# A change to a kernel

A Trainium2 kernel in raw Bass. Each change is traced through the code before it is run; then its result is given, and at the end why.

## The inputs

From the reference program:

~~~python
kernel_name = 'mk_sandwich_d4_jaxref_r8_18dee2'
~~~

The reference program's inputs, by name, type and shape:

~~~text
L0_attn_x: float32 [8, 256, 128]
L0_attn_qkv_w: float32 [128, 384]
L0_attn_qkv_b: float32 [384]
L0_attn_out_w: float32 [128, 128]
L0_attn_out_b: float32 [128]
L0_ffn_sg: float32 [352, 128]
L0_ffn_su: float32 [352, 128]
L0_ffn_sd: float32 [128, 352]
L0_ffn_rg: float32 [7, 352, 128]
L0_ffn_ru: float32 [7, 352, 128]
L0_ffn_rd: float32 [7, 128, 352]
L0_ffn_wr: float32 [7, 128]
L0_ffn_rb: float32 [7]
L1_attn_w_qkv: float32 [128, 384]
L1_attn_w_out: float32 [128, 128]
L1_attn_b_out: float32 [128]
L1_ffn_Wp1: float32 [128, 128]
L1_ffn_bp1: float32 [128]
L1_ffn_Wp2: float32 [128, 8]
L1_ffn_bp2: float32 [8]
L1_ffn_W1: float32 [8, 128, 256]
L1_ffn_b1: float32 [8, 256]
L1_ffn_W2: float32 [8, 256, 128]
L1_ffn_b2: float32 [8, 128]
L1_ffn_Wo: float32 [128, 128]
L1_ffn_bo: float32 [128]
L2_attn_Wq: float32 [128, 1024]
L2_attn_Wk: float32 [128, 256]
L2_attn_Wv: float32 [128, 256]
L2_attn_Wpost: float32 [1024, 128]
L2_ffn_Wp1: float32 [128, 128]
L2_ffn_bp1: float32 [128]
L2_ffn_Wp2: float32 [128, 8]
L2_ffn_bp2: float32 [8]
L2_ffn_W1: float32 [8, 128, 256]
L2_ffn_b1: float32 [8, 256]
L2_ffn_W2: float32 [8, 256, 128]
L2_ffn_b2: float32 [8, 128]
L2_ffn_Wo: float32 [128, 128]
L2_ffn_bo: float32 [128]
L3_attn_Wq: float32 [128, 128]
L3_attn_Wk: float32 [128, 128]
L3_attn_Wv: float32 [128, 128]
L3_attn_Wo: float32 [128, 128]
L3_ffn_centroid: float32 [8, 128]
L3_ffn_Wg: float32 [8, 128, 342]
L3_ffn_bg: float32 [8, 342]
L3_ffn_W1: float32 [8, 128, 342]
L3_ffn_b1: float32 [8, 342]
L3_ffn_W2: float32 [8, 342, 128]
L3_ffn_b2: float32 [8, 128]
~~~

## The kernel

This version passes the check below. Parts that the changes do not touch are left out, as marked.

~~~python
from contextlib import ExitStack
import numpy as np
import concourse.bass as bass
from concourse import mybir
F32 = mybir.dt.float32
F32R = mybir.dt.float32r
U32 = mybir.dt.uint32
BF16 = mybir.dt.bfloat16
ALU = mybir.AluOpType
ACT = mybir.ActivationFunctionType
AX = mybir.AxisListType.X
P = 128
SEQS = 8
SEQ = 256
T = SEQ // P
TILES = SEQS * T
NH = 16
NG = 4
HG = NH // NG
EPS = 1e-5
MASKED = -1e30
BANK = 512
D8 = 8
D64 = 64
# ... lines 25 to 32 left out
class Signal:
    def __init__(self, sem, per):
        self.sem, self.per = sem, per
    def credit(self, eng):
        eng.sem_inc(self.sem, DEPTH * self.per)
    def at(self, i, c, back=0):
        assert 1 <= c <= self.per and 0 <= back <= DEPTH
        return i * self.per + ((DEPTH - back) * self.per + c)
def own_wait(eng, sem):
    eng.sem_inc(sem, 1)
class Chain:
    def __init__(self, sem, per):
        self.sem, self.sig, self.per, self.n = sem, Signal(sem, per), per, 0
    def begin(self, i):
        self.i, self.n = i, 0
    def next(self):
        self.n += 1
        return self.sem
    def so_far(self):
        return self.sig.at(self.i, self.n)
    def end(self):
        assert self.n == self.per, f"{self.n} signals, not {self.per}"
def merge(*parts):
    parts = list(parts)
    while parts:
        for part in list(parts):
            if next(part, "end") == "end":
                parts.remove(part)
def skip(n):
    for _ in range(n):
        yield
def issue(part):
    for _ in part:
        pass
def pipeline(eng, front, back):
    issue(front(0, 0))
    with eng.Fori(0, (SEQS - 2) // 2) as t:
        merge(back(t * 2, 0), front(t * 2 + 1, 1))
# ... lines 71 to 76 stand in the diff
        self.sems = []
        ctx.callback(self.release)
        self.dve_waited, self.sp_waited = self.sem("dve_waited"), self.sem("sp_waited")
        self.ps = ctx.enter_context(nc.psum_tensor(f"{name}_banks", [P, 8, BANK], F32))
    def sb(self, name, shape, dt=F32):
        return self.ctx.enter_context(self.nc.sbuf_tensor(f"{self.name}_{name}", shape, dt))
    def sem(self, name):
        self.sems.append(self.nc.alloc_semaphore(name=f"{self.name}_{name}"))
        return self.sems[-1]
# ... lines 86 to 88 left out
    def sig(self, name, per):
        return Signal(self.sem(name), per)
class Norm:
# ... lines 92 to 100 left out
    CHAIN = 2
    def moments(self, nc, dve, chain, src):
        for j in range(self.n):
            last = nc.vector.bn_stats(self.stats[:, j, :], src(j))
        last.then_inc(chain.next(), 1)
        dve.wait_ge(chain.sem, chain.so_far())
# ... lines 107 to 109 left out
        last.then_inc(chain.next(), 1)
        dve.wait_ge(chain.sem, chain.so_far())
        nc.vector.tensor_scalar(self.var[:, :], self.mean_var[:, :, 1], EPS, None, ALU.add).then_inc(
# ... lines 113 to 120 left out
def add_normed(nc, dve, chain, norm, i, x, tile0, f):
    dve.wait_ge(norm.rstd_ready.sem, norm.rstd_ready.at(i, 1))
    for j in range(norm.n):
        last = norm.apply(nc, j, f[:, j, :], f[:, j, :])
    last.then_inc(chain.next(), 1)
    dve.wait_ge(chain.sem, chain.so_far())
    for j in range(norm.n):
        last = nc.vector.tensor_tensor(x[:, tile0 + j, :], x[:, tile0 + j, :], f[:, j, :], ALU.add)
    last.then_inc(chain.next(), 1)
def attention8(nc, g, layer, blob):
    causal, rope = layer == 0, layer == 1
    FILLS = 3 if causal else 4
    SCALE = float(D8) ** -0.5
    DV = D8 + 1
    COLS = 32
    x = g.x
    with ExitStack() as ctx:
        st = Stage(nc, ctx, f"a{layer}")
        ps = st.ps
        n_w = blob.shape[1]
        w = st.sb("w", [P, n_w])
        at, off = {}, 0
# ... lines 143 to 161 left out
        V = [st.sb(f"V{k}", [P, T, NH, COLS]) for k in range(2)]
        raw = [st.sb(f"raw{k}", [P, SEQ]) for k in range(2)]
        pick = st.sb("pick", [P, HG * DV])
        rowmax = st.sb("rowmax", [P, T, NH])
        mrow = [[st.sb(f"mrow{k}{j}", [NG, SEQ], F32R) for j in range(NG)] for k in range(2)]
        probs = [st.sb(f"probs{k}", [P, FILLS, BANK]) for k in range(2)]
        recip = st.sb("recip", [P, T, NH])
        cx = st.sb("cx", [P, T, P])
        cxT = st.sb("cxT", [P, SEQ])
# ... lines 171 to 174 left out
        y_ready, yT_ps, yT_ready = st.sig("y_ready", 1), st.sig("yT_ps", 1), st.sig("yT_ready", 1)
        qk_ps, qk_ready = st.sig("qk_ps", 1), st.sig("qk_ready", 1)
        hi_ready, lo_ready = st.sig("hi_ready", 1), st.sig("lo_ready", 1)
        v_ps, v_ready = st.sig("v_ps", 1), st.sig("v_ready", 1)
        stack_ps, stack_ready = st.sig("stack_ps", 4), st.sig("stack_ready", 4)
        score_ps, rowmax_ready = st.sig("score_ps", NG * FILLS), st.sig("rowmax_ready", NG * FILLS)
        max_ps, mrow_ready = st.sig("max_ps", NG), st.sig("mrow_ready", NG)
        mrow_placed = [st.sem(f"mrow_placed{j}") for j in range(NG)]
        sT_ps, exp_done = st.sig("sT_ps", NG * FILLS), st.sig("exp_done", NG * FILLS)
        pv_done, raw_ready, picked = st.sig("pv_done", NG), st.sig("raw_ready", NG), st.sig("picked", NG)
        cx_ready = st.sig("cx_ready", 1)
        cxT_ps, cxT_ready = st.sig("cxT_ps", 1), st.sig("cxT_ready", 1)
        out_ps, f_ready = st.sig("out_ps", 1), st.sig("f_ready", 1)
        front_chain = Chain(st.sem("dve_front"), Norm.CHAIN + (2 if rope else 0))
        back_chain = Chain(st.sem("dve_back"), Norm.CHAIN + 3)
        Q_HI, Q_LO, K_HI, K_LO = (4 * k for k in range(4))
        HEAD = 6
# ... lines 192 to 194 left out
        def _(sp):
# ... lines 196 to 200 left out
            def front(i, p):
                yield from skip(HEAD + FILLS + 2)
                for j in range(NG):
                    sp.wait_ge(mrow_ready.sem, mrow_ready.at(i, j + 1))
                    sp.dma_start(QT[p][32 * j + ROWS:32 * j + ROWS + 1, :, :].bitcast(F32),
                                 mrow[p][j][:, :].bitcast(F32)).then_inc(
                        mrow_placed[j], 16)
                    yield from skip(FILLS)
# ... lines 209 to 213 left out
            def front(i, p):
                norm_in.power(nc, pool, i, g.minus_half)
                yield
            def back(i, p):
                yield from skip(GROUPS + 2)
                norm_out.power(nc, pool, i, g.minus_half)
                yield
# ... lines 221 to 342 left out
            def to_sbuf(i, m):
                act.wait_ge(pv_done.sem, pv_done.at(i, m + 1))
                if m < 2:
                    act.wait_ge(picked.sem, picked.at(i, m + 3, 1))
                else:
                    act.wait_ge(picked.sem, picked.at(i, m - 1))
                nc.scalar.activation(raw[m % 2][:, :], ps[:, 6, 0:SEQ], ACT.Copy).then_inc(raw_ready.sem, 1)
# ... lines 350 to 523 left out
def load_experts(nc, g, layer, src_gu, src_down, w):
    width = F_EXP[layer]
    last_rows = width - (FC - 1) * P
    with ExitStack() as ctx:
        st = Stage(nc, ctx, f"w{layer}")
# ... lines 529 to 543 left out
        def _(sp):
# ... lines 545 to 552 left out
        def _(act):
# ... lines 554 to 561 left out
        def _(dve):
# ... lines 563 to 573 left out
def experts(nc, g, layer, blob, w):
# ... lines 575 to 582 left out
    with ExitStack() as ctx:
        st = Stage(nc, ctx, f"m{layer}")
        ps = st.ps
        wb = st.sb("w", [P, blob.shape[1]])
        at = columns(wb, MOE[layer])
# ... lines 588 to 620 left out
        y_ready, yT_ps, yT_ready = st.sig("y_ready", 1), st.sig("yT_ps", 1), st.sig("yT_ready", 1)
# ... lines 622 to 628 left out
        accT_ready, f_ps, f_ready = st.sig("accT_ready", 1), st.sig("f_ps", 1), st.sig("f_ready", 1)
        front_chain = Chain(st.sem("dve_front"), Norm.CHAIN + (9 if by_distance else 9))
        back_chain = Chain(st.sem("dve_back"), Norm.CHAIN + 2)
        block = ctx.enter_context(nc.Block())
        def run_pipeline(eng, front, back, finish):
            issue(front(0))
            merge(back(0), front(1))
            with eng.Fori(1, RUNS - 1) as t:
# ... lines 637 to 644 stand in the diff
        @block.gpsimd
        def _(pool):
            for s in [norm_in.rstd_ready, norm_out.rstd_ready, gated_done] + ([dist_ready] if by_distance else []):
                s.credit(pool)
            def front(k):
                yield from skip(6)
                norm_in.power(nc, pool, k, g.minus_half)
                yield from skip(8)
                if by_distance:
                    pool.wait_ge(d2_ready.sem, d2_ready.at(k, 1))
                    nc.gpsimd.tensor_tensor(score[:, :, :], score[:, :, :],
                                            g.plus_half[:, 0:RT * NE].rearrange("p (t e) -> p t e", t=RT),
                                            ALU.pow).then_inc(dist_ready.sem, 1)
            def back(i):
                for n in range(N):
# ... lines 660 to 667 left out
                    nc.gpsimd.tensor_tensor(gated[n % 2][0:r, :], gate[n % 2][0:r, :], weights[e % 2][0:r, :],
                                            ALU.mult).then_inc(gated_done.sem, 1)
                    yield
            def finish(i):
                yield from skip(7)
                norm_out.power(nc, pool, i, g.minus_half)
                yield
            run_pipeline(pool, front, back, finish)
        @block.vector
        def _(dve):
# ... lines 678 to 686 left out
            if by_distance:
# ... lines 688 to 692 left out
                nc.vector.tensor_tensor(c2[:, 0:NE], at["router"], at["router"], ALU.mult).then_inc(c2_sq, 1)
                dve.wait_ge(c2_sq, 1)
                nc.vector.tensor_scalar(c2[:, 2 * NE:3 * NE], at["router"], -2.0, None, ALU.mult).then_inc(c2_sq, 1)
# ... lines 696 to 800 left out
            def back(i):
                for n in range(N):
                    if n >= 1:
                        hidden(i, n - 1)
                    if n >= 2:
                        low_part(i, n - 2)
                    yield
# ... lines 808 to 977 left out
            def finish(i):
                for n in range(N - 3, N):
                    down(i, n)
                    yield
                yield
                pe.wait_ge(accT_ready.sem, accT_ready.at(i, 1))
                for t in range(RT):
                    last = nc.tensor.transpose(ps[:, 6, t * P:(t + 1) * P], accT[:, t * P:(t + 1) * P], g.ident[:, :])
                last.then_inc(f_ps.sem, 1)
                yield
# ... lines 988 to 992 left out
    at, off = {}, 0
    for name, width in names:
        at[name] = tensor[:, off:off + width]
# ... lines 996 to 1001 left out
        st = Stage(nc, ctx, f"f{layer}")
        ps = st.ps
        wb = st.sb("w", [P, blob.shape[1]])
        at = columns(wb, SEL)
# ... lines 1006 to 1018 left out
        y_ready, yT_ps, yT_ready = st.sig("y_ready", 1), st.sig("yT_ps", 1), st.sig("yT_ready", 1)
# ... lines 1020 to 1024 left out
        out_ps, f_ready = st.sig("out_ps", 1), st.sig("f_ready", 1)
        front_chain = Chain(st.sem("dve_front"), Norm.CHAIN + 2)
        back_chain = Chain(st.sem("dve_back"), Norm.CHAIN + 3)
# ... lines 1028 to 1031 left out
            def front(i, p):
                yield
                yield
                yield
                sp.wait_ge(chosen_ready.sem, chosen_ready.at(i, 1))
                own_wait(sp, st.sp_waited)
                sp.wait_ge(f_ready.sem, f_ready.at(i, 1, 2))
                own_wait(sp, st.sp_waited)
                e = sp.value_load(chosen[p][0:1, 0:1], min_val=0, max_val=NE - 1)
                sp.dma_start(expert[p][:, :], experts_dram[e, :, :]).then_inc(expert_loaded[p], 16)
                yield
# ... lines 1043 to 1047 left out
            def front(i, p):
                norm_in.power(nc, pool, i, g.minus_half)
                yield
            def back(i, p):
                yield
                yield
                norm_out.power(nc, pool, i, g.minus_half)
                yield
# ... lines 1056 to 1112 left out
            def front(i, p):
                yield
                act.wait_ge(yT_ps.sem, yT_ps.at(i, 1))
                act.wait_ge(h_ps.sem, h_ps.at(i, 2, 2))
                nc.scalar.activation(yT[p][:, :], ps[:, 0, 0:SEQ], ACT.Copy).then_inc(yT_ready.sem, 1)
                yield
                act.wait_ge(nav_ps.sem, nav_ps.at(i, 1))
                nc.scalar.activation(nav[:, :], ps[:, 1, 0:1], ACT.Gelu, bias=at["nav_b"]).then_inc(nav_ready.sem, 1)
                yield
            def back(i, p):
                act.wait_ge(expert_loaded[p], (i - p) * 8 + 16)
                for c in range(2):
                    act.wait_ge(h_ps.sem, h_ps.at(i, c + 1))
                    nc.scalar.activation(hT[:, c, :], ps[:, 2 + c, 0:SEQ], ACT.Gelu, bias=ex[p]["b1"][:, c:c + 1]).then_inc(
                        h_ready.sem, 1)
                yield
                act.wait_ge(r_ps.sem, r_ps.at(i, 1))
                nc.scalar.activation(rT[:, :], ps[:, 4, 0:SEQ], ACT.Identity, bias=ex[p]["b2"]).then_inc(r_ready.sem, 1)
                yield
# ... lines 1132 to 1174 left out
def channel_attention(nc, g, blob):
    SCALE = float(D8) ** -0.5
    x = g.x
    with ExitStack() as ctx:
        st = Stage(nc, ctx, "a3")
        ps = st.ps
        wb = st.sb("w", [P, blob.shape[1]])
        at = columns(wb, MIX)
# ... lines 1183 to 1187 left out
        top, neg_top, total, recip = (st.sb(n, [P, 1]) for n in ("top", "neg_top", "total", "recip"))
        cxT = st.sb("cxT", [P, SEQ])
# ... lines 1190 to 1192 left out
        y_ready, yT_ps, yT_ready = st.sig("y_ready", 1), st.sig("yT_ps", 1), st.sig("yT_ready", 1)
        qk_ps, qk_ready, v_ps, v_ready = (st.sig(n, 1) for n in ("qk_ps", "qk_ready", "v_ps", "v_ready"))
        z_ps, top_ready, exp_ready, zn_ready = (st.sig(n, 1) for n in ("z_ps", "top_ready", "exp_ready", "zn_ready"))
        cxT_ps, cxT_ready, out_ps, f_ready = (st.sig(n, 1) for n in ("cxT_ps", "cxT_ready", "out_ps", "f_ready"))
        front_chain = Chain(st.sem("dve_front"), Norm.CHAIN)
        back_chain = Chain(st.sem("dve_back"), Norm.CHAIN + 5)
        block = ctx.enter_context(nc.Block())
        @block.sync
        def _(sp):
            sp.dma_start(wb[:, :], blob).then_inc(loaded, 16)
        @block.gpsimd
        def _(pool):
            norm_in.rstd_ready.credit(pool)
            norm_out.rstd_ready.credit(pool)
            def front(i, p):
                norm_in.power(nc, pool, i, g.minus_half)
                yield
            def back(i, p):
                yield
                yield
                yield
                norm_out.power(nc, pool, i, g.minus_half)
                yield
            pipeline(pool, front, back)
        @block.vector
        def _(dve):
# ... lines 1219 to 1222 left out
            def front(i, p):
                front_chain.begin(i)
                norm_in.moments(nc, dve, front_chain, lambda j: x[:, i * T + j, :])
                dve.wait_ge(norm_in.rstd_ready.sem, norm_in.rstd_ready.at(i, 1))
                for j in range(T):
                    last = norm_in.apply(nc, j, y[:, j, :], x[:, i * T + j, :])
                last.then_inc(y_ready.sem, 1)
                yield
                front_chain.end()
# ... lines 1232 to 1258 left out
        def _(act):
# ... lines 1260 to 1262 left out
            def front(i, p):
                yield
                act.wait_ge(yT_ps.sem, yT_ps.at(i, 1))
                nc.scalar.activation(yT[:, :], ps[:, 0, 0:SEQ], ACT.Copy).then_inc(yT_ready.sem, 1)
                yield
                act.wait_ge(qk_ps.sem, qk_ps.at(i, 1))
                nc.scalar.activation(qk[p][:, :, :], ps[:, 1, :].rearrange("p (t d) -> p t d", t=T), ACT.Copy).then_inc(
                    qk_ready.sem, 1)
                act.wait_ge(v_ps.sem, v_ps.at(i, 1))
                nc.scalar.activation(vT[p][:, :], ps[:, 0, 0:SEQ], ACT.Copy).then_inc(v_ready.sem, 1)
                yield
            def back(i, p):
                act.wait_ge(top_ready.sem, top_ready.at(i, 1))
                act.wait_ge(zn_ready.sem, zn_ready.at(i, 1, 1))
                nc.scalar.activation(z_exp[:, :], z[:, :], ACT.Exp, bias=neg_top[:, :], scale=SCALE,
                                     accum_out=total[:, :]).then_inc(exp_ready.sem, 1)
                yield
                yield
                act.wait_ge(cxT_ps.sem, cxT_ps.at(i, 1))
                nc.scalar.activation(cxT[:, :], ps[:, 3, 0:SEQ], ACT.Copy).then_inc(cxT_ready.sem, 1)
                yield
            pipeline(act, front, back)
        @block.tensor
        def _(pe):
# ... lines 1287 to 1290 left out
            def front(i, p):
                yield
                pe.wait_ge(y_ready.sem, y_ready.at(i, 1))
                pe.wait_ge(v_ready.sem, v_ready.at(i, 1, 1))
                for t in range(T):
                    last = nc.tensor.transpose(ps[:, 0, t * P:(t + 1) * P], y[:, t, :], g.ident[:, :])
                last.then_inc(yT_ps.sem, 1)
                yield
                pe.wait_ge(yT_ready.sem, yT_ready.at(i, 1))
# ... lines 1300 to 1304 left out
                mm(ps[:, 0, 0:SEQ], at["wv"], yT[:, :], start=True, stop=True).then_inc(v_ps.sem, 1)
                yield
            def back(i, p):
# ... lines 1308 to 1315 left out
                pe.wait_ge(v_ready.sem, v_ready.at(i, 1))
                pe.wait_ge(cxT_ready.sem, cxT_ready.at(i, 1, 1))
                mm(ps[:, 3, 0:SEQ], zn[:, :], vT[p][:, :], start=True, stop=True).then_inc(cxT_ps.sem, 1)
                yield
                pe.wait_ge(cxT_ready.sem, cxT_ready.at(i, 1))
                pe.wait_ge(f_ready.sem, f_ready.at(i, 1, 1))
                for t in range(T):
                    last = mm(ps[:, 4, t * P:(t + 1) * P], cxT[:, t * P:(t + 1) * P], at["wo"], start=True, stop=True)
# ... lines 1324 to 1333 stand in the diff
        st = Stage(nc, ctx, "a2")
        ps = st.ps
        wb = st.sb("w", [P, blob.shape[1]])
        at = columns(wb, GQA)
        y = [st.sb(f"y{k}", [P, T, P]) for k in range(2)]
        f = st.sb("f", [P, T, P])
# ... lines 1340 to 1354 stand in the diff
        y_ready, yT_ps, yT_ready = st.sig("y_ready", 1), st.sig("yT_ps", 1), st.sig("yT_ready", 1)
        q_ps, q_hi_ready, q_lo_ready = st.sig("q_ps", NG), st.sig("q_hi_ready", NG), st.sig("q_lo_ready", NG)
        k_ps, k_hi_ready, k_lo_ready = st.sig("k_ps", 2), st.sig("k_hi_ready", 2), st.sig("k_lo_ready", 2)
        v_ps, v_ready = st.sig("v_ps", 1), st.sig("v_ready", 1)
        FILLS = 4
        score_ps, rowmax_ready = st.sig("score_ps", NG * FILLS), st.sig("rowmax_ready", NG * FILLS)
# ... lines 1361 to 1386 stand in the diff
            norm_out.rstd_ready.credit(pool)
# ... lines 1388 to 1412 stand in the diff
            dve.wait_ge(constants, 3)
            def front(i, p):
# ... lines 1415 to 1421 stand in the diff
                yield
                yield
                for j in range(NG):
                    dve.wait_ge(q_hi_ready.sem, q_hi_ready.at(i, j + 1))
# ... lines 1426 to 1431 left out
                for n in range(2):
                    dve.wait_ge(k_hi_ready.sem, k_hi_ready.at(i, n + 1))
                    bank = ps[:, (n + 1) % 2, :].rearrange("p (g t) -> p g t", g=2)
                    for half, rows in enumerate((slice(0, D64), slice(D64, P))):
                        last = nc.vector.tensor_tensor(K["lo"][p][rows, half, 2 * n:2 * n + 2, :], bank[rows],
                                                       K["hi"][p][rows, half, 2 * n:2 * n + 2, :].bitcast(F32),
# ... lines 1438 to 1447 stand in the diff
                    for n in range(FILLS):
                        c = j * FILLS + n
                        dve.wait_ge(score_ps.sem, score_ps.at(i, c + 1))
# ... lines 1451 to 1492 stand in the diff
                yield
                act.wait_ge(yT_ps.sem, yT_ps.at(i, 1))
                nc.scalar.activation(yT[:, :], ps[:, 0, 0:SEQ], ACT.Copy).then_inc(yT_ready.sem, 1)
                yield
                act.wait_ge(sT_ps.sem, sT_ps.at(i, NG * FILLS, 2))
                for j in range(NG):
                    act.wait_ge(q_ps.sem, q_ps.at(i, j + 1))
                    nc.scalar.activation(Q["hi"][p][:, 2 * j:2 * j + 2, :],
                                         ps[:, (j + 1) % 2, :].rearrange("p (h t) -> p h t", h=2), ACT.Copy).then_inc(
                        q_hi_ready.sem, 1)
                    if j == 1:
                        yield
                for n in range(2):
                    act.wait_ge(k_ps.sem, k_ps.at(i, n + 1))
                    bank = ps[:, (n + 1) % 2, :].rearrange("p (g t) -> p g t", g=2)
# ... lines 1508 to 1552 stand in the diff
            def front(i, p):
                yield
                pe.wait_ge(y_ready.sem, y_ready.at(i, 1))
                pe.wait_ge(mrow_ready.sem, mrow_ready.at(i, NG, 1))
                for t in range(T):
                    last = nc.tensor.transpose(ps[:, 0, t * P:(t + 1) * P], y[p][:, t, :], g.ident[:, :])
                last.then_inc(yT_ps.sem, 1)
                yield
                pe.wait_ge(yT_ready.sem, yT_ready.at(i, 1))
                for j in range(NG):
# ... lines 1563 to 1568 left out
                    last.then_inc(q_ps.sem, 1)
                    if j == 1:
                        yield
                for n in range(2):
                    pe.wait_ge(q_lo_ready.sem, q_lo_ready.at(i, n + 3))
                    for h in range(2):
                        o = 2 * n + h
                        last = mm(ps[:, (n + 1) % 2, h * SEQ:(h + 1) * SEQ], at["wk"][:, o * P:(o + 1) * P], yT[:, :],
                                  start=True, stop=True)
                    last.then_inc(k_ps.sem, 1)
                pe.wait_ge(k_lo_ready.sem, k_lo_ready.at(i, 1))
# ... lines 1580 to 1590 stand in the diff
                            else:
                                pe.wait_ge(rowmax_ready.sem, rowmax_ready.at(i, c - 1))
                            t, pair = n // 2, 2 * j + n % 2
                            for h in range(2):
# ... lines 1595 to 1614 stand in the diff
                    pe.wait_ge(exp_done.sem, exp_done.at(i, NG * FILLS - 1 + c, 1))
                else:
                    pe.wait_ge(exp_done.sem, exp_done.at(i, c - 1))
                t, pair = n // 2, 2 * j + n % 2
                keys = slice(t * P, (t + 1) * P)
                bank = ps[:, 4 + c % 2, :]
                mm(bank, ones_row[:, :], maxima[:, j, (n % 2) * BANK:(n % 2 + 1) * BANK], start=True, stop=False)
                for h in range(2):
                    o = bank[:, h * SEQ:(h + 1) * SEQ]
                    mm(o, K["hi"][p][:, h, j, keys], Q["hi"][p][:, pair, :], start=False, stop=False)
# ... lines 1625 to 1679 stand in the diff
}
class Globals:
    pass
def expert_weights(nc, ctx, layer):
    sb = lambda name, shape: ctx.enter_context(nc.sbuf_tensor(f"e{layer}_{name}", shape, F32R))
    return {f"{k}_{part}": sb(f"{k}_{part}", shape) for part in ("hi", "lo")
            for k, shape in (("gu", [P, NE, 2 * F_EXP[layer]]), ("down", [P, NE, FC, P]))}
def program(nc, a, out_dram, only=None):
    g = Globals()
    with ExitStack() as ctx:
        def sb(name, shape, dt=F32):
            return ctx.enter_context(nc.sbuf_tensor(name, shape, dt))
        g.x = sb("x", [P, TILES, P])
        g.ident = sb("ident", [P, P])
# ... lines 1694 to 1697 left out
        with nc.semaphore("x_loaded") as x_loaded, nc.Block() as block:
            @block.sync
            def _(sp):
                sp.dma_start(g.x[:, :, :], a["x"].rearrange("b (t p) d -> p (b t) d", p=P)).then_inc(x_loaded, 16)
                sp.dma_start(g.ident[:, :], a["ident"]).then_inc(x_loaded, 16)
# ... lines 1703 to 1705 left out
            def _(dve):
# ... lines 1707 to 1731 left out
        with nc.semaphore("x_stored") as x_stored, nc.Block() as block:
            @block.sync
            def _(sp):
                sp.dma_start(out_dram.rearrange("b (t p) d -> p (b t) d", p=P), g.x[:, :, :]).then_inc(x_stored, 16)
                sp.wait_ge(x_stored, 16)
def packed(inputs):
# ... lines 1738 to 1770 left out
    turned = qkv1[:, :2 * P].reshape(P, 2 * NH, 2, D8 // 2)[:, :, ::-1].reshape(P, 2 * P)
    a["att1"] = np.hstack([qkv1[:, :2 * P], turned, qkv1[:, 2 * P:], f32("L1_attn_w_out"), rows(f32("L1_attn_b_out")),
                           cos, sin])
    for k in (1, 2):
        c = lambda n: f32(f"L{k}_ffn_{n}")
        a[f"ffn{k}"] = np.hstack([c("Wp1"), cols(c("bp1")), c("Wp2"), rows(c("bp2")), c("Wo"), rows(c("bo"))])
        w2 = c("W2").reshape(NE, 2, P, P).transpose(0, 2, 1, 3).reshape(NE, P, 2 * P)
        a[f"experts{k}"] = np.concatenate([c("W1"), w2, c("b1").reshape(NE, 2, P).transpose(0, 2, 1),
# ... lines 1779 to 1786 stand in the diff
    iota = rows(np.arange(NE, dtype=np.float32))
    t = lambda k: f32(k).T
    pad = lambda v, n: np.pad(v, [(0, n - v.shape[0])] + [(0, 0)] * (v.ndim - 1))
    gate0, up0, down0 = (np.concatenate([f32(f"L0_ffn_r{c}"), f32(f"L0_ffn_s{c}")[None]]) for c in "gud")
    a["gu0"] = np.concatenate([gate0.transpose(0, 2, 1), up0.transpose(0, 2, 1)], axis=2)
    a["down0"] = down0.transpose(0, 2, 1)
    logit_bias = np.full((NE,), MASKED, np.float32)
# ... lines 1794 to 1816 left out
~~~

## The check

Each version is built for the chip and then run in the instruction-level simulator with its race detector on. The run must end, and the outputs must be finite and agree with the reference within bounds. A version can fail by a data race, a semaphore race, a deadlock, NaN or inf, wrong values, a read of memory that it has not written, or a refusal by the build. The simulator fills memory that was never written with NaN and refuses most reads of bytes that still belong to an earlier tile.

## Change 1, to the kernel above

~~~diff
--- before.py
+++ after.py
@@ -71,6 +71,16 @@
         merge(back(t * 2 + 1, 1), front(t * 2 + 2, 0))
     merge(back(SEQS - 2, 0), front(SEQS - 1, 1))
     issue(back(SEQS - 1, 1))
+def pipeline3(eng, front, back, finish):
+    issue(front(0, 0))
+    merge(back(0, 0), front(1, 1))
+    with eng.Fori(0, (SEQS - 2) // 2) as t:
+        merge(finish(t * 2), back(t * 2 + 1, 1), front(t * 2 + 2, 0))
+        merge(finish(t * 2 + 1), back(t * 2 + 2, 0), front(t * 2 + 3, 1))
+    merge(finish(SEQS - 2), back(SEQS - 1, 1))
+    issue(finish(SEQS - 1))
+def nothing(*_):
+    return iter(())
 class Stage:
     def __init__(self, nc, ctx, name):
         self.nc, self.ctx, self.name = nc, ctx, name
@@ -637,8 +647,6 @@
                 merge(finish(t - 1), back(t), front(t + 1))
             merge(finish(RUNS - 2), back(RUNS - 1))
             issue(finish(RUNS - 1))
-        def nothing(i):
-            return skip(0)
         @block.sync
         def _(sp):
             sp.dma_start(wb[:, :], blob).then_inc(loaded, 16)
@@ -1324,10 +1332,11 @@
                 last.then_inc(out_ps.sem, 1)
                 yield
             pipeline(pe, front, back)
-GQA = [("wq", NH * D64), ("wk", NG * P), ("wv", NG * D64), ("wpost", NH * D64)]
+GQA = [("wq", NH * D64), ("wk", NG * P), ("wv", NG * D64), ("wpost", NH * D64),
+       ("spread_sums", NH // 2 * P)]
 def grouped_attention(nc, g, blob):
     SCALE = float(D64) ** -0.5
-    DV = D64 + 1
+    COLS = 32
     PAIRS = NH // 2
     x = g.x
     with ExitStack() as ctx:
@@ -1340,15 +1349,17 @@
         yT = st.sb("yT", [P, SEQ])
         Q = {part: [st.sb(f"q_{part}{k}", [P, PAIRS, SEQ], F32R) for k in range(2)] for part in ("hi", "lo")}
         K = {part: [st.sb(f"k_{part}{k}", [P, 2, NG, SEQ], F32R) for k in range(2)] for part in ("hi", "lo")}
-        V = [st.sb(f"V{k}", [P, T, NG, DV]) for k in range(2)]
+        V = [st.sb(f"V{k}", [P, T, NG, D64]) for k in range(2)]
+        sum_cols = st.sb("sum_cols", [P, NG, COLS])
         rowmax = st.sb("rowmax", [P, T, NH])
         mrow = [st.sb(f"mrow{k}", [NG, SEQ], F32R) for k in range(NG)]
         maxima = st.sb("maxima", [P, NG, HG * SEQ], F32R)
         ones_row = st.sb("ones_row", [P, P], F32R)
         ones_raw = st.sb("ones_raw", [P, P])
         probs = [st.sb(f"probs{k}", [P, 4, BANK]) for k in range(2)]
-        recip = st.sb("recip", [P, HG])
-        cx = st.sb("cx", [P, T, NH * D64])
+        recip = st.sb("recip", [P, SEQ])
+        skip_y = st.sb("skip_y", [P, T, P])
+        craw = st.sb("craw", [P, PAIRS, SEQ])
         cxT = st.sb("cxT", [P, PAIRS, SEQ])
         norm_in, norm_out = Norm(st, "in", T), Norm(st, "out", T)
         loaded, constants = st.sem("loaded"), st.sem("constants_ready")
@@ -1361,26 +1372,28 @@
         max_ps, mrow_ready = st.sig("max_ps", NG), st.sig("mrow_ready", NG)
         mrow_placed = [st.sem(f"mrow_placed{j}") for j in range(NG)]
         sT_ps, exp_done = st.sig("sT_ps", NG * FILLS), st.sig("exp_done", NG * FILLS)
-        pv_done, cx_ready = st.sig("pv_done", NG * T), st.sig("cx_ready", NG * T)
-        cxT_ps, cxT_ready = st.sig("cxT_ps", NG), st.sig("cxT_ready", NG)
+        pv_done, craw_ready = st.sig("pv_done", NG), st.sig("craw_ready", NG)
+        recip_ready, recip_ps, cxT_ready = st.sig("recip_ready", 1), st.sig("recip_ps", NG), st.sig("cxT_ready", NG)
+        skip_ready = st.sig("skip_ready", 1)
         out_ps, f_ready = st.sig("out_ps", 1), st.sig("f_ready", 1)
         front_chain = Chain(st.sem("dve_front"), Norm.CHAIN)
-        back_chain = Chain(st.sem("dve_back"), Norm.CHAIN + 2 + NG * T)
+        back_chain = Chain(st.sem("dve_back"), Norm.CHAIN + 2)
+        HEAD = 5
+        FINISH = 8
         block = ctx.enter_context(nc.Block())
         @block.sync
         def _(sp):
             sp.dma_start(wb[:, :], blob).then_inc(loaded, 16)
             def front(i, p):
-                for _ in range(5):
-                    yield
+                yield from skip(HEAD + FILLS + 2)
                 for j in range(NG):
                     sp.wait_ge(mrow_ready.sem, mrow_ready.at(i, j + 1))
                     own_wait(sp, st.sp_waited)
                     sp.wait_ge(sT_ps.sem, sT_ps.at(i, (j + 1) * FILLS, 1))
                     sp.dma_start(maxima[0:1, j, :].rearrange("p (h q) -> p h q", h=HG).bitcast(F32),
                                  mrow[j][:, :].bitcast(F32)).then_inc(mrow_placed[j], 16)
-                    yield
-            pipeline(sp, front, lambda i, p: iter(()))
+                    yield from skip(FILLS)
+            pipeline3(sp, front, nothing, nothing)
         @block.gpsimd
         def _(pool):
             norm_in.rstd_ready.credit(pool)
@@ -1388,25 +1401,26 @@
             def front(i, p):
                 norm_in.power(nc, pool, i, g.minus_half)
                 yield
-            def back(i, p):
-                for _ in range(7):
-                    yield
+            def finish(i):
+                yield from skip(7)
                 norm_out.power(nc, pool, i, g.minus_half)
                 yield
-            pipeline(pool, front, back)
+            pipeline3(pool, front, nothing, finish)
         @block.vector
         def _(dve):
             for s in (norm_in.var_ready, norm_out.var_ready, y_ready, q_lo_ready, k_lo_ready, v_ready,
-                      rowmax_ready, cx_ready, f_ready, front_chain.sig, back_chain.sig):
+                      rowmax_ready, recip_ready, cxT_ready, skip_ready, f_ready, front_chain.sig, back_chain.sig):
                 s.credit(dve)
             for k in range(2):
                 for part in ("hi", "lo"):
                     nc.vector.memset(K[part][k][D64:P, 0, :, :].bitcast(F32), 0.0)
                     nc.vector.memset(K[part][k][0:D64, 1, :, :].bitcast(F32), 0.0)
-                nc.vector.memset(V[k][:, :, :, D64:DV], 1.0)
             nc.vector.memset(maxima[:, :, :].bitcast(F32), 0.0)
+            nc.vector.memset(sum_cols[:, :, :], 0.0)
             nc.vector.memset(ones_raw[:, :], 0.0).then_inc(constants, 1)
             dve.wait_ge(constants, 1)
+            for j in range(NG):
+                nc.vector.memset(sum_cols[:, j, :].rearrange("p (c r) -> p c r", r=NG)[:, :, j:j + 1], 1.0)
             nc.vector.memset(ones_raw[0:1, :], 1.0).then_inc(constants, 1)
             dve.wait_ge(constants, 2)
             nc.vector.tensor_copy(ones_row[:, :], ones_raw[:, :]).then_inc(constants, 1)
@@ -1415,7 +1429,7 @@
                 front_chain.begin(i)
                 norm_in.moments(nc, dve, front_chain, lambda j: x[:, i * T + j, :])
                 dve.wait_ge(norm_in.rstd_ready.sem, norm_in.rstd_ready.at(i, 1))
-                dve.wait_ge(f_ready.sem, f_ready.at(i, 1, 2))
+                dve.wait_ge(skip_ready.sem, skip_ready.at(i, 1, 2))
                 for j in range(T):
                     last = norm_in.apply(nc, j, y[p][:, j, :], x[:, i * T + j, :])
                 last.then_inc(y_ready.sem, 1)
@@ -1438,10 +1452,10 @@
                                                        ALU.subtract)
                     last.then_inc(k_lo_ready.sem, 1)
                 dve.wait_ge(v_ps.sem, v_ps.at(i, 1))
-                dve.wait_ge(pv_done.sem, pv_done.at(i, NG * T, 2))
-                nc.vector.tensor_copy(V[p][:, :, :, 0:D64],
+                dve.wait_ge(pv_done.sem, pv_done.at(i, NG, 2))
+                nc.vector.tensor_copy(V[p][:, :, :, :],
                                       ps[:, 1, :].rearrange("p (t g d) -> p t g d", t=T, g=NG)).then_inc(v_ready.sem, 1)
-                yield
+                yield from skip(HEAD - 3)
                 for j in range(NG):
                     if j == 0:
                         dve.wait_ge(max_ps.sem, max_ps.at(i, NG, 1))
@@ -1451,42 +1465,39 @@
                         t, h = n // 2, 4 * j + 2 * (n % 2)
                         nc.vector.reduce_max(rowmax[:, t, h:h + 2], ps[:, 2 + c % 2, :].rearrange("p (h k) -> p h k", h=2),
                                              AX).then_inc(rowmax_ready.sem, 1)
-                    yield
+                        yield
                 front_chain.end()
             def back(i, p):
+                yield from skip(FINISH)
+                dve.wait_ge(y_ready.sem, y_ready.at(i, 1))
+                nc.vector.tensor_copy(skip_y[:, :, :], y[p][:, :, :]).then_inc(skip_ready.sem, 1)
+                yield
+            def finish(i):
                 back_chain.begin(i)
+                dve.wait_ge(pv_done.sem, pv_done.at(i, NG))
+                nc.vector.reciprocal(recip[:, :], ps[:, 7, 0:SEQ]).then_inc(recip_ready.sem, 1)
                 yield
                 for j in range(NG):
-                    for t in range(T):
-                        dve.wait_ge(pv_done.sem, pv_done.at(i, j * T + t + 1))
-                        if t == 0 and j == 0:
-                            dve.wait_ge(cxT_ps.sem, cxT_ps.at(i, NG, 1))
-                        c = ps[:, 6, 0:HG * DV].rearrange("p (h d) -> p h d", h=HG)
-                        nc.vector.reciprocal(recip[:, :], c[:, :, D64]).then_inc(back_chain.next(), 1)
-                        dve.wait_ge(back_chain.sem, back_chain.so_far())
-                        nc.vector.tensor_tensor(
-                            cx[:, t, j * HG * D64:(j + 1) * HG * D64].rearrange("p (h d) -> p h d", h=HG), c[:, :, 0:D64],
-                            recip[:, :].rearrange("p (h o) -> p h o", o=1).to_broadcast([P, HG, D64]),
-                            ALU.mult).then_inc(cx_ready.sem, 1)
-                        dve.wait_ge(cx_ready.sem, cx_ready.at(i, j * T + t + 1))
+                    dve.wait_ge(recip_ps.sem, recip_ps.at(i, j + 1))
+                    dve.wait_ge(craw_ready.sem, craw_ready.at(i, j + 1))
+                    nc.vector.tensor_tensor(cxT[:, 2 * j:2 * j + 2, :], ps[:, 6, :].rearrange("p (h t) -> p h t", h=2),
+                                            craw[:, 2 * j:2 * j + 2, :], ALU.mult).then_inc(cxT_ready.sem, 1)
                     yield
-                yield
-                yield
                 dve.wait_ge(out_ps.sem, out_ps.at(i, 1))
-                nc.vector.tensor_tensor(f[:, :, :], ps[:, 7, 0:SEQ].rearrange("p (t d) -> p t d", t=T), y[p][:, :, :],
-                                        ALU.add).then_inc(f_ready.sem, 1)
+                nc.vector.tensor_copy(f[:, :, :], ps[:, 7, SEQ:2 * SEQ].rearrange("p (t d) -> p t d", t=T)).then_inc(
+                    f_ready.sem, 1)
+                yield
                 dve.wait_ge(f_ready.sem, f_ready.at(i, 1))
                 norm_out.moments(nc, dve, back_chain, lambda j: f[:, j, :])
-                yield
+                yield from skip(2)
                 add_normed(nc, dve, back_chain, norm_out, i, x, i * T, f)
                 dve.wait_ge(back_chain.sem, back_chain.so_far())
                 back_chain.end()
-                yield
-            pipeline(dve, front, back)
+            pipeline3(dve, front, back, finish)
         @block.scalar
         def _(act):
             nc.scalar.preload_act_table(ACT.Exp)
-            for s in (yT_ready, q_hi_ready, k_hi_ready, mrow_ready, exp_done, cxT_ready):
+            for s in (yT_ready, q_hi_ready, k_hi_ready, mrow_ready, exp_done, craw_ready):
                 s.credit(act)
             act.wait_ge(constants, 3)
             def front(i, p):
@@ -1508,45 +1519,41 @@
                     for half, rows in enumerate((slice(0, D64), slice(D64, P))):
                         last = nc.scalar.activation(K["hi"][p][rows, half, 2 * n:2 * n + 2, :], bank[rows], ACT.Copy)
                     last.then_inc(k_hi_ready.sem, 1)
-                yield
-                yield
+                yield from skip(HEAD - 1)
                 for j in range(NG):
+                    yield from skip(FILLS)
                     act.wait_ge(max_ps.sem, max_ps.at(i, j + 1))
                     pe_bank = j % 2
-                    if j == 0:
-                        act.wait_ge(sT_ps.sem, sT_ps.at(i, NG * FILLS, 1))
+                    act.wait_ge(sT_ps.sem, sT_ps.at(i, (j + 1) * FILLS, 1))
                     nc.scalar.activation(mrow[j][:, :], ps[0:NG, pe_bank, 0:SEQ], ACT.Copy, scale=-1.0).then_inc(
                         mrow_ready.sem, 1)
-                    yield
             def back(i, p):
-                for j in range(NG):
-                    if j < 2:
-                        act.wait_ge(pv_done.sem, pv_done.at(i, (j + 3) * T, 1))
-                    else:
-                        act.wait_ge(pv_done.sem, pv_done.at(i, (j - 1) * T))
+                for j in range(NG + 1):
                     for n in range(FILLS):
-                        c = j * FILLS + n
-                        act.wait_ge(sT_ps.sem, sT_ps.at(i, c + 1))
-                        nc.scalar.activation(probs[j % 2][:, n, :], ps[:, 4 + c % 2, :], ACT.Exp,
-                                             scale=SCALE).then_inc(exp_done.sem, 1)
-                    if j >= 2:
-                        transposed(i, j - 2)
-                    yield
-                transposed(i, 2)
-                yield
-                transposed(i, 3)
-                yield
-            def transposed(i, m):
-                act.wait_ge(cxT_ps.sem, cxT_ps.at(i, m + 1))
-                if m == 0:
-                    act.wait_ge(out_ps.sem, out_ps.at(i, 1, 1))
-                nc.scalar.activation(cxT[:, 2 * m:2 * m + 2, :], ps[:, 7, :].rearrange("p (h t) -> p h t", h=2),
-                                     ACT.Copy).then_inc(cxT_ready.sem, 1)
-            pipeline(act, front, back)
+                        if n == 0 and j > 1:
+                            to_sbuf(i, j - 2)
+                        if j < NG:
+                            if n == 0 and j < 2:
+                                act.wait_ge(pv_done.sem, pv_done.at(i, j + 3, 1))
+                            elif n == 0:
+                                act.wait_ge(pv_done.sem, pv_done.at(i, j - 1))
+                            c = j * FILLS + n
+                            act.wait_ge(sT_ps.sem, sT_ps.at(i, c + 1))
+                            nc.scalar.activation(probs[j % 2][:, n, :], ps[:, 4 + c % 2, :], ACT.Exp,
+                                                 scale=SCALE).then_inc(exp_done.sem, 1)
+                        yield
+                to_sbuf(i, NG - 1)
+                yield
+            def to_sbuf(i, m):
+                act.wait_ge(pv_done.sem, pv_done.at(i, m + 1))
+                act.wait_ge(cxT_ready.sem, cxT_ready.at(i, m + 1, 1))
+                nc.scalar.activation(craw[:, 2 * m:2 * m + 2, :], ps[:, 6, :].rearrange("p (h t) -> p h t", h=2),
+                                     ACT.Copy).then_inc(craw_ready.sem, 1)
+            pipeline3(act, front, back, nothing)
         @block.tensor
         def _(pe):
             mm = nc.tensor.matmul
-            for s in (yT_ps, q_ps, k_ps, v_ps, score_ps, max_ps, sT_ps, pv_done, cxT_ps, out_ps):
+            for s in (yT_ps, q_ps, k_ps, v_ps, score_ps, max_ps, sT_ps, pv_done, recip_ps, out_ps):
                 s.credit(pe)
             pe.wait_ge(loaded, 16)
             pe.wait_ge(constants, 3)
@@ -1580,11 +1587,11 @@
                 for t in range(T):
                     last = mm(ps[:, 1, t * SEQ:(t + 1) * SEQ], yT[:, t * P:(t + 1) * P], at["wv"], start=True, stop=True)
                 last.then_inc(v_ps.sem, 1)
-                yield
+                yield from skip(HEAD - 3)
                 pe.wait_ge(k_lo_ready.sem, k_lo_ready.at(i, 2))
                 for j in range(NG + 1):
-                    if j < NG:
-                        for n in range(FILLS):
+                    for n in range(FILLS):
+                        if j < NG:
                             c = j * FILLS + n
                             if c < 2:
                                 pe.wait_ge(rowmax_ready.sem, rowmax_ready.at(i, NG * FILLS - 1 + c, 1))
@@ -1595,20 +1602,20 @@
                                 last = mm(ps[:, 2 + c % 2, h * SEQ:(h + 1) * SEQ], Q["hi"][p][:, pair, t * P:(t + 1) * P],
                                           K["hi"][p][:, h, j, :], start=True, stop=True)
                             last.then_inc(score_ps.sem, 1)
-                    if j > 0:
-                        m = j - 1
-                        pe.wait_ge(rowmax_ready.sem, rowmax_ready.at(i, j * FILLS))
-                        if m == 0:
-                            pe.wait_ge(k_lo_ready.sem, k_lo_ready.at(i, 2))
-                        elif m == 1:
-                            pe.wait_ge(v_ready.sem, v_ready.at(i, 1))
-                        else:
-                            pe.wait_ge(mrow_ready.sem, mrow_ready.at(i, m - 1))
-                        for t in range(T):
-                            last = nc.tensor.transpose(ps[0:NG, m % 2, t * P:(t + 1) * P], rowmax[:, t, 4 * m:4 * m + 4],
-                                                       g.ident[:, :])
-                        last.then_inc(max_ps.sem, 1)
-                    yield
+                        if j > 0 and n == 1:
+                            m = j - 1
+                            pe.wait_ge(rowmax_ready.sem, rowmax_ready.at(i, j * FILLS))
+                            if m == 0:
+                                pe.wait_ge(k_lo_ready.sem, k_lo_ready.at(i, 2))
+                            elif m == 1:
+                                pe.wait_ge(v_ready.sem, v_ready.at(i, 1))
+                            else:
+                                pe.wait_ge(mrow_ready.sem, mrow_ready.at(i, m - 1))
+                            for t in range(T):
+                                last = nc.tensor.transpose(ps[0:NG, m % 2, t * P:(t + 1) * P], rowmax[:, t, 4 * m:4 * m + 4],
+                                                           g.ident[:, :])
+                            last.then_inc(max_ps.sem, 1)
+                        yield
             def scores(i, p, j, n):
                 c = j * FILLS + n
                 if c < 2:
@@ -1625,55 +1632,64 @@
                     mm(o, K["hi"][p][:, h, j, keys], Q["lo"][p][:, pair, :], start=False, stop=False)
                     last = mm(o, K["lo"][p][:, h, j, keys], Q["hi"][p][:, pair, :], start=False, stop=h == 1)
                 last.then_inc(sT_ps.sem, 1)
-            def values(i, p, j, t):
-                c = j * T + t
-                pe.wait_ge(exp_done.sem, exp_done.at(i, (j + 1) * FILLS))
-                if c == 0:
-                    pe.wait_ge(cx_ready.sem, cx_ready.at(i, NG * T, 1))
-                else:
-                    pe.wait_ge(cx_ready.sem, cx_ready.at(i, c))
-                for h in range(HG):
+            def values(i, p, m, u):
+                if u == 0:
+                    pe.wait_ge(exp_done.sem, exp_done.at(i, (m + 1) * FILLS))
+                    if m == 0:
+                        pe.wait_ge(cxT_ready.sem, cxT_ready.at(i, NG, 1))
+                    else:
+                        pe.wait_ge(craw_ready.sem, craw_ready.at(i, m))
+                for kt in range(T):
+                    for h in range(2):
+                        mm(ps[h * D64:(h + 1) * D64, 6, u * SEQ:(u + 1) * SEQ], V[p][:, kt, m, :],
+                           probs[m % 2][:, 2 * kt + u, h * SEQ:(h + 1) * SEQ], start=kt == 0, stop=kt == T - 1)
+                if u == 1:
+                    if m == 0:
+                        pe.wait_ge(f_ready.sem, f_ready.at(i, 1, 1))
                     for kt in range(T):
-                        s0 = (h % 2) * SEQ + t * P
-                        last = mm(ps[:, 6, h * DV:(h + 1) * DV], probs[j % 2][:, 2 * kt + h // 2, s0:s0 + P],
-                                  V[p][:, kt, j, :], start=kt == 0, stop=kt == T - 1)
-                last.then_inc(pv_done.sem, 1)
-            def transposed(i, m):
-                pe.wait_ge(cx_ready.sem, cx_ready.at(i, (m + 1) * T))
-                if m == 0:
-                    pe.wait_ge(f_ready.sem, f_ready.at(i, 1, 1))
-                else:
-                    pe.wait_ge(cxT_ready.sem, cxT_ready.at(i, m))
-                for h in range(2):
-                    for t in range(T):
-                        o = (2 * m + h) * P
-                        last = nc.tensor.transpose(ps[:, 7, h * SEQ + t * P:h * SEQ + (t + 1) * P], cx[:, t, o:o + P],
-                                                   g.ident[:, :])
-                last.then_inc(cxT_ps.sem, 1)
+                        for h in range(HG):
+                            last = mm(ps[h * COLS:(h + 1) * COLS, 7, 0:SEQ], sum_cols[:, m, :],
+                                      probs[m % 2][:, 2 * kt + h // 2, (h % 2) * SEQ:(h % 2 + 1) * SEQ],
+                                      start=m == 0 and kt == 0, stop=m == NG - 1 and kt == T - 1)
+                    last.then_inc(pv_done.sem, 1)
             def back(i, p):
-                for j in range(NG + 2):
+                for j in range(NG + 1):
+                    for n in range(FILLS):
+                        if j < NG:
+                            if n == 0:
+                                pe.wait_ge(mrow_placed[j], i * 16 + 16)
+                            scores(i, p, j, n)
+                        if j > 0 and n >= 2:
+                            values(i, p, j - 1, n - 2)
+                        yield
+            def finish(i):
+                yield
+                for j in range(NG + 1):
                     if j < NG:
-                        pe.wait_ge(mrow_placed[j], i * 16 + 16)
-                        scores(i, p, j, 0)
-                        scores(i, p, j, 1)
-                    if 0 < j <= NG:
-                        values(i, p, j - 1, 0)
-                    if j < NG:
-                        scores(i, p, j, 2)
-                        scores(i, p, j, 3)
-                    if 0 < j <= NG:
-                        values(i, p, j - 1, 1)
-                    if j >= 2:
-                        transposed(i, j - 2)
+                        pe.wait_ge(recip_ready.sem, recip_ready.at(i, 1))
+                        if j == 0:
+                            pe.wait_ge(craw_ready.sem, craw_ready.at(i, NG))
+                        else:
+                            pe.wait_ge(cxT_ready.sem, cxT_ready.at(i, j))
+                        for u in range(2):
+                            last = mm(ps[:, 6, u * SEQ:(u + 1) * SEQ], at["spread_sums"][:, (2 * j + u) * P:(2 * j + u + 1) * P],
+                                      recip[:, :], start=True, stop=True)
+                        last.then_inc(recip_ps.sem, 1)
+                    if j > 0:
+                        if j == 1:
+                            pe.wait_ge(skip_ready.sem, skip_ready.at(i, 1))
+                            mm(ps[:, 7, SEQ:2 * SEQ], g.ident[:, :], skip_y[:, :, :].rearrange("p t d -> p (t d)"),
+                               start=True, stop=False)
+                        pe.wait_ge(cxT_ready.sem, cxT_ready.at(i, j))
+                        for pair in (2 * j - 2, 2 * j - 1):
+                            for t in range(T):
+                                last = mm(ps[:, 7, SEQ + t * P:SEQ + (t + 1) * P], cxT[:, pair, t * P:(t + 1) * P],
+                                          at["wpost"][:, pair * P:(pair + 1) * P], start=False,
+                                          stop=pair == PAIRS - 1 and t == T - 1)
+                        if j == NG:
+                            last.then_inc(out_ps.sem, 1)
                     yield
-                pe.wait_ge(cxT_ready.sem, cxT_ready.at(i, NG))
-                for t in range(T):
-                    for pair in range(PAIRS):
-                        last = mm(ps[:, 7, t * P:(t + 1) * P], cxT[:, pair, t * P:(t + 1) * P],
-                                  at["wpost"][:, pair * P:(pair + 1) * P], start=pair == 0, stop=pair == PAIRS - 1)
-                last.then_inc(out_ps.sem, 1)
-                yield
-            pipeline(pe, front, back)
+            pipeline3(pe, front, back, finish)
 ATT8 = {
     0: [("wqk", 2 * P), ("wv", P), ("wo", P), ("vb", P), ("ob", P), ("qkb", 2)],
     1: [("wqk", 2 * P), ("wrot", 2 * P), ("wv", P), ("wo", P), ("ob", P), ("cos", 2 * SEQ), ("sin", 2 * SEQ)],
@@ -1779,8 +1795,12 @@
                                            c("b2")[:, :, None]], axis=2)
     wk = f32("L2_attn_Wk").reshape(P, NG, 1, D64)
     post = f32("L2_attn_Wpost").reshape(NH // 2, P, P).transpose(1, 0, 2).reshape(P, NH * D64)
+    spread_sums = np.zeros((P, NG, 2, 2, D64), np.float32)
+    for j in range(NG):
+        for h in range(HG):
+            spread_sums[32 * h + j, j, h // 2, h % 2] = 1.0
     a["att2"] = np.hstack([f32("L2_attn_Wq"), np.broadcast_to(wk, (P, NG, 2, D64)).reshape(P, NG * P),
-                           f32("L2_attn_Wv"), post])
+                           f32("L2_attn_Wv"), post, spread_sums.reshape(P, -1)])
     head = np.arange(P) // D8
     blocks = np.where(head[:, None] == head[None, :], 0.0, MASKED).astype(np.float32)
     a["att3"] = np.hstack([f32("L3_attn_Wq").T, f32("L3_attn_Wk").T, f32("L3_attn_Wv").T, f32("L3_attn_Wo").T, blocks])
~~~

### Trace

1. The hunks in order.
- `pipeline3` and a global `nothing` are added, and the local `nothing` in `experts` goes.
- `GQA` gains `spread_sums`, 1024 columns.
- Buffers: V loses its ones column. `sum_cols`, `skip_y` and `craw` are new, `recip` becomes [P, SEQ], and `cx` goes.
- Signals: `craw_ready`, `recip_ready`, `recip_ps` and `skip_ready` are new. `pv_done` becomes NG per item and `cxT_ready` passes to Vector.
- SP, Pool, Vector, Scalar and Tensor are reshaped into front/back/finish. Banks 6 and 7 get new uses.
- `packed` builds the spread matrix.

2. `pipeline3` trips, SEQS = 8. The prologue runs front 0, then back 0 with front 1. The loop runs t = 0..2: finish 0..5, back 1..6, front 2..7. The tail runs finish 6 with back 7, then finish 7. Every item appears once, with parity p right. `nothing(*_)` returns an exhausted iterator, which both `merge` and `issue` accept.

3. Space and widths. Removing `cx` (8192 B) pays for `craw` (8192 B). `w` grows 4096 B, and `sum_cols`, `recip` and `skip_y` add about 2.5 KiB. The visible stage buffers total about 143 KiB per partition and x is 8 KiB. What else is resident is left out, so no total can be formed; growth is about 6.5 KiB. `hstack` appends 4·2·2·64 = 1024 columns, equal to `NH // 2 * P`.

4. Head mapping. Fill n has `t, pair = n // 2, 2 * j + n % 2`. `values` puts fill 2kt+u, half h, on partitions 64h.. and columns u·SEQ, so head 2u+h of group m. Sums: head h reads fill 2kt + h//2, half h%2, and goes to partitions 32h... `sum_cols[:, m]` is one at columns 4c+m, so row 32h+4c+m holds group m's sum; the other groups add 0 there. After m = 3 all 128 rows are positive sums, so the reciprocal is finite. `spread_sums[32 * h + j, j, h // 2, h % 2] = 1.0` picks row 32h+j into block u = h//2, half h%2, matching `craw[:, 2 * j:2 * j + 2, :]`. The layout of `cxT` agrees with `wpost` as before.

5. Does a start flag wipe an open sum in bank 7? The Trainium skill's PSUM page says that a starting matmul clears bits over the whole bank for the quadrants it writes. Sums start at m = 0, kt = 0, one quadrant per h, and accumulate to m = 3. The other start is the `g.ident` matmul in finish. In a merge, Tensor's finish(i) runs ident in round 2 and `out_ps` in round 5; back(i+1) reaches `values(.., 0, 1)` at j=1, n=3, round 7. finish(i)'s ident follows all of back(i). So the groups never interleave, and `f_ready.at(i, 1, 1)` keeps the new sums from Vector's f copy. Before ident, `recip_ready` shows the sums were read. The out group starts over 256 columns, then adds 128-column pieces with `start=False` on set bits. The last stop is on t=1 only; the skill says `last_mm` has no effect.

6. Bank 6. `values` u=0 and u=1 use separate columns; u=1's start clears bits of finished columns only, and data stays. For m ≥ 1 `craw_ready.at(i, m)` orders Scalar's copy before overwriting. Finish's j=0 waits `craw_ready.at(i, NG)`; later j wait `cxT_ready.at(i, j)`, after Vector's read. The next item's m = 0 waits `cxT_ready.at(i, NG, 1)`. No two engines are left unordered there.

7. Could `skip_y` be overwritten before Tensor reads it? Vector writes it in back(i+1), round 8 (`skip(FINISH)`). In that merge finish(i) runs first, and its round 5 waits `out_ps.at(i, 1)`. `out_ps` follows ident on Tensor, whose matmuls finish in program order. The `out_ps` wait closes it. The `y[p]` rewrite waits `skip_ready.at(i, 1, 2)`; Tensor's older read of it is covered because front(i-2) on Vector already waited `q_hi_ready`, downstream of the transposes.

8. The remaining single buffers. `craw` m is rewritten after `cxT_ready.at(i, m + 1, 1)`, the multiply that read it. `cxT` is rewritten only after Vector's wait on the previous `out_ps`. `recip` is rewritten after `pv_done(i, NG)`, which Tensor raises after the previous spread matmuls. `probs[j%2]` waits `pv_done.at(i, j - 1)` or, for j < 2, `at(i, j + 3, 1)`, i.e. group j+2 of the previous item. The last sum matmul raises it, so both uses of `probs` are covered. V waits `pv_done.at(i, NG, 2)`.

9. The weakened wait in Scalar's front: `sT_ps.at(i, (j + 1) * FILLS, 1)` now guards each `mrow[j]`. Those matmuls followed Tensor's `mrow_placed[j]` wait, so the DMA had read `mrow[j]`. SP's own `sT_ps` wait still covers `maxima`.

10. Deadlock, round by round in a middle merge. Vector r0 needs `pv_done(i, 4)`, raised at Tensor's round 19 of the earlier merge. Tensor r1 needs `recip_ready` (Vector r0) and `craw_ready` 4 (Scalar r20 earlier). Vector r1..4 need Tensor r1..4; Tensor r2..5 need Vector r1..4; Vector r5 needs Tensor r5. Scalar's `to_sbuf(m)` at round 4(m+2) needs `pv_done` from Tensor round 4m+7. Tensor's `values(m+1)` at round 4m+10 needs that copy. Front: score fills at rounds 5+4j+n, maxima at 10+4m, mrow at 11+4m; Scalar's mrow 0 needs `sT_ps` 4, already done. Every dependence points back or to an earlier part of the same round; no cycle. Some Vector front lines are left out and are not relied on further.

11. Counts and constants. `back_chain` is CHAIN + 2: two in `moments`, two in `add_normed`. Each new signal is credited by its sole producer: `recip_ready`, `cxT_ready` and `skip_ready` on Vector, `craw_ready` on Scalar, `recip_ps` on Tensor. Pool's finish power at round 7 follows Vector's moments at round 6, and add follows at round 8. `sum_cols` gets zeros before `constants` 1 and ones before 2; Tensor waits 3.

12. Legality. Outputs start at partitions 0/32/64/96 with M = 32, or 0/64 with M = 64. N is 256, within one bank. The multiply takes one PSUM and one SBUF input. Both operands are F32 in every new matmul. Nothing is refused on printed lines.

13. No fault was found. The riskiest access is bank 7, shared by the long sum group and the output group; `pe.wait_ge(f_ready.sem, f_ready.at(i, 1, 1))` together with Tensor's order closes it. The forecast is a pass, with residual risk in the unseen space total and hidden lines.

Verdict before the run: it passes the check (chance of passing: 85 in 100).

### Result

The version passed the check.

## Why change 1 passed

A near version deadlocked:

~~~text
DeadlockException: Deadlock detected!
simulate(): machine quiescent with 28 timeline(s) still parked — deadlock:
  core 0 I-8198: parked on SemWait { wait: SyncWait { sync_type: semaphore, id: 123, ant_name: Some("a2_mrow_ready"), wait_mode: sem_ge_imm, wait_value: Some(13), wait_reg: None }, receive_overhead_ns: 0 }
  core 0 I-8316: parked on SemWait { wait: SyncWait { sync_type: semaphore, id: 103, ant_name: Some("a2_in_var_ready"), wait_mode: sem_ge_reg, wait_value: None, wait_reg: Some("Pool_tmp_8313") }, receive_overhead_ns: 35 }
[cut]
~~~

From that version to this one:

~~~diff
--- before.py
+++ after.py
@@ -1485,7 +1485,6 @@
                     yield
                 dve.wait_ge(out_ps.sem, out_ps.at(i, 1))
-                dve.wait_ge(skip_ready.sem, skip_ready.at(i, 1))
-                nc.vector.tensor_tensor(f[:, :, :], ps[:, 7, SEQ:2 * SEQ].rearrange("p (t d) -> p t d", t=T),
-                                        skip_y[:, :, :], ALU.add).then_inc(f_ready.sem, 1)
+                nc.vector.tensor_copy(f[:, :, :], ps[:, 7, SEQ:2 * SEQ].rearrange("p (t d) -> p t d", t=T)).then_inc(
+                    f_ready.sem, 1)
                 yield
                 dve.wait_ge(f_ready.sem, f_ready.at(i, 1))
@@ -1526,6 +1525,5 @@
                     act.wait_ge(max_ps.sem, max_ps.at(i, j + 1))
                     pe_bank = j % 2
-                    if j == 0:
-                        act.wait_ge(sT_ps.sem, sT_ps.at(i, NG * FILLS, 1))
+                    act.wait_ge(sT_ps.sem, sT_ps.at(i, (j + 1) * FILLS, 1))
                     nc.scalar.activation(mrow[j][:, :], ps[0:NG, pe_bank, 0:SEQ], ACT.Copy, scale=-1.0).then_inc(
                         mrow_ready.sem, 1)
@@ -1679,10 +1677,14 @@
                         last.then_inc(recip_ps.sem, 1)
                     if j > 0:
+                        if j == 1:
+                            pe.wait_ge(skip_ready.sem, skip_ready.at(i, 1))
+                            mm(ps[:, 7, SEQ:2 * SEQ], g.ident[:, :], skip_y[:, :, :].rearrange("p t d -> p (t d)"),
+                               start=True, stop=False)
                         pe.wait_ge(cxT_ready.sem, cxT_ready.at(i, j))
                         for pair in (2 * j - 2, 2 * j - 1):
                             for t in range(T):
                                 last = mm(ps[:, 7, SEQ + t * P:SEQ + (t + 1) * P], cxT[:, pair, t * P:(t + 1) * P],
-                                          at["wpost"][:, pair * P:(pair + 1) * P], start=pair == 0 and t == 0,
-                                          stop=pair == PAIRS - 1)
+                                          at["wpost"][:, pair * P:(pair + 1) * P], start=False,
+                                          stop=pair == PAIRS - 1 and t == T - 1)
                         if j == NG:
                             last.then_inc(out_ps.sem, 1)
~~~

The weakest place was Scalar's front in `pipeline3`, which now runs fill by fill beside the previous item's back. Scalar reaches its first `mrow` at round 11, having issued exps 0 to 11 of that item. Tensor's fill c waits `exp_done.at(i, c - 1)`: fill 13 needs 12 exps and passes, while fill 14 needs 13.

The near version asked for `sT_ps.at(i, NG * FILLS, 1)` there, all 16 fills. `sT_ps` stops at 14, Scalar cannot reach exp 12, and neither moves. The message fits: `a2_mrow_ready` never reaches 13, which is the first mrow of item 1 if DEPTH (left out) is 2; SP is the likely waiter. The Pool wait on `a2_in_var_ready` is a likely consequence.

The passing line `act.wait_ge(sT_ps.sem, sT_ps.at(i, (j + 1) * FILLS, 1))` asks for 4, 8, 12, 16 at rounds 11, 15, 19, 23, and Tensor issues those fills at rounds 3, 7, 11, 15. It still protects `mrow[j]`, because those fills followed `mrow_placed[j]`.

The earlier kernel held the 16-fill wait safely: one back round issued four exps, so all were issued by round 3 and the wait came at round 5.

The rule comes from the code; the message shows the stall.

On a chip. No chip run of this version is shown, and a pass in the simulator leaves that open.

The trace in hindsight. The forecast was right. Step 10 decided it, with step 9 showing that the shorter wait still protects `mrow[j]`. Step 10 is false in "Every dependence points back or to an earlier part of the same round": Vector's r1 to r4 and Tensor's r1 to r4 both lie in finish, so the dependence is on the same part of the same round; no cycle follows. Step 10 tested `sT_ps` only for mrow 0; mrow 1 to 3 need 8, 12 and 16, which are met. Step 12 leaves out the spread, `g.ident` and `wpost` matmuls, whose M is 128, and its "N is 256" is false of the `wpost` pieces, which are 128 columns wide; all of them still lie within one bank. Steps 3 and 10 named left-out lines; the result settles the unseen space total and the hidden Vector front lines for the simulator.

To carry over. When a merged pipeline is cut into finer rounds, check each wait on a count from the neighbouring item against how many of its own producing steps the waiting engine has issued by that round, since a wait for the full count can block the engine that must supply the rest.
